# A change to a kernel

A Trainium2 kernel in raw Bass. Each change is traced through the code before it is run; then its result is given, and at the end why.

## The inputs

From the reference program:

~~~python
kernel_name = 'mk_gps_d1_gnn_r8_198a88'
~~~

The reference program's inputs, by name, type and shape:

~~~text
x: float32 [6250, 256]
src: int32 [206250]
dst: int32 [206250]
edge_attr_16: float32 [206250, 16]
L0_gnn_W1: float32 [256, 256]
L0_gnn_b1: float32 [256]
L0_gnn_W2: float32 [256, 256]
L0_gnn_b2: float32 [256]
L0_gnn_eps: float32 [1]
L0_mix_Wq: float32 [256, 256]
L0_mix_Wkv: float32 [512, 256]
L0_mix_Wproj: float32 [256, 256]
L0_mix_bproj: float32 [256]
L0_ffn_W_ih: float32 [1024, 256]
L0_ffn_W_hh: float32 [1024, 256]
L0_ffn_b_ih: float32 [1024]
L0_ffn_b_hh: float32 [1024]
L0_ffn_W_lin: float32 [2, 256]
L0_ffn_b_lin: float32 [2]
L0_ffn_fw_att: float32 [1, 256]
L0_ffn_bw_att: float32 [1, 256]
~~~

## The kernel

This version passes the check below. Parts that the changes do not touch are left out, as marked.

~~~python
from contextlib import ExitStack
import concourse.bass as bass
from concourse import mybir
F32 = mybir.dt.float32
BF16 = mybir.dt.bfloat16
I32 = mybir.dt.int32
ALU = mybir.AluOpType
ACT = mybir.ActivationFunctionType
AX = mybir.AxisListType.X
ds = bass.ds
P = 128
N, D = 6250, 256
E = 206250
TP = 125
NT = N // TP
BN = 250
NB = N // BN
EPS = 1e-5
XCH = 5
XT = NT // XCH
EB = 2048
EJ = EB // P
NS = -(-E // EB)
ETAIL = E - (NS - 1) * EB
WIN = 128
WSHIFT = 7
G4 = 4 * D
LS = 50
CH = N // LS
HC = 2 * CH
TOL2 = float(2.0 ** -16) ** 2
COUNT_FROM_ONE = ("m_mm", "pj_ps", "step_done", "pool_tick", "xt_A", "xt_agg", "pj_act", "h_v", "so_act", "k_v", "q_v",
                  "mix_st", "pass_mm", "pre_st0", "pre_st1", "pre_used0", "pre_used1")
BIG = 12800
def build(nc, a, out):
    x, src, dst = a["x"], a["src"], a["dst"]
    xn_d = nc.dram_tensor("xn_rows", (N + 1, D), F32).ap()
    mix_d = nc.dram_tensor("x_plus_mix", (NB, P, 2 * BN), F32).ap()
    pre_d = nc.dram_tensor("gates_of_x", (LS, P, 4 * HC), F32).ap()
    win_d = nc.dram_tensor("windows", (NS, 2), I32).ap()
    with ExitStack() as ctx:
        def sb(name, cols, dt=F32, parts=P):
            return ctx.enter_context(nc.sbuf_tensor(name, [parts, cols], dt))
        def sem(name):
            return ctx.enter_context(nc.semaphore(name))
        bufA, bufB, bufC = sb("bufA", BIG), sb("bufB", BIG), sb("bufC", BIG)
        x_rows = bufA[0:TP, 0:NT * D].rearrange("p (t d) -> p t d", d=D)
        xnT = bufA[:, 0:2 * N].rearrange("p (c n) -> p c n", c=2)
        ls_in = bufA[:, 0:LS * HC].rearrange("p (t c j) -> p t c j", c=2, j=CH)
        cum = bufA[:, 0:2 * (N + 1)].rearrange("p (c n) -> p c n", c=2)
        raw_ih = bufB[:, 0:8 * D].rearrange("p (m d) -> p m d", d=D)
        raw_hh = bufB[:, 8 * D:16 * D].rearrange("p (m d) -> p m d", d=D)
        raw_q = bufB[:, 16 * D:18 * D].rearrange("p (m d) -> p m d", d=D)
        raw_kv = bufB[:, 18 * D:22 * D].rearrange("p (m d) -> p m d", d=D)
        raw_p = bufB[:, 22 * D:24 * D].rearrange("p (m d) -> p m d", d=D)
        agg = bufB[:, :].rearrange("p (c n) -> p c n", c=2)
        hs = bufB[:, 0:(LS + 1) * HC].rearrange("p (t c j) -> p t c j", c=2, j=CH)
        pre_out = [bufB[:, 256 + v * 4 * HC:256 + (v + 1) * 4 * HC].rearrange("p (g n) -> p g n", g=4) for v in range(2)]
        pre_in = [bufA[:, v * 4 * HC:(v + 1) * 4 * HC].rearrange("p (g n) -> p g n", g=4) for v in range(2)]
        dst_i = bufC[0:NS, 0:EB].bitcast(I32)
        src_i = bufC[0:NS, EB:2 * EB].bitcast(I32)
        dst_f = bufC[0:NS, 2 * EB:3 * EB]
        src_f = bufC[0:NS, 3 * EB:4 * EB]
        gath = bufC[:, 0:2 * EJ * D].rearrange("p (u j d) -> p u j d", u=2, d=D)
        onehot = bufC[:, 2 * EJ * D:2 * EJ * D + EJ * WIN].rearrange("p (j w) -> p j w", w=WIN)
        x1T = bufC[:, 0:2 * N].rearrange("p (c n) -> p c n", c=2)
        wih, whh = sb("wih", 2 * G4), sb("whh", 2 * G4)
        wq, wk, wv, wp = (sb(n, 2 * D) for n in ("wq", "wk", "wv", "wp"))
        wihv, whhv = (w[:, :].rearrange("p (k o) -> p k o", k=2) for w in (wih, whh))
        wqv, wkv, wvv, wpv = (w[:, :].rearrange("p (k o) -> p k o", k=2) for w in (wq, wk, wv, wp))
        rel_buf = sb("rel_buf", EJ * NS)
        relT = rel_buf[:, :].rearrange("p (j s) -> p j s", j=EJ)
        w1v, w2v = (rel_buf[:, v * 2 * D:(v + 1) * 2 * D].rearrange("p (k o) -> p k o", k=2) for v in range(2))
        src_buf = sb("src_buf", EJ * NS, I32)
        srcT = src_buf[:, :].rearrange("p (j s) -> p j s", j=EJ)
        whb = [src_buf[:, c * G4 // 2:(c + 1) * G4 // 2].bitcast(BF16) for c in range(2)]
        idx = sb("idx", 2 * EJ, I32)[:, :].rearrange("p (u j) -> p u j", u=2)
        ident = sb("ident", P)
        iota_f, pass_off = sb("iota_f", WIN), sb("pass_off", N // WIN + 2)
        ones = sb("ones", P)
# ... lines 81 to 95 left out
        eps_ln = sb("eps_ln", 1)
        mn, mx = sb("mn", 1), sb("mx", 1)
        win_i = sb("win_i", 4, I32)
        win_row = sb("win_row", 2 * NS, I32, 1)
        tick = sb("tick", 32)
        ctxb = sb("ctxb", 2 * P)[:, :].rearrange("p (a n) -> p a n", a=2)
        ksb = sb("ksb", 2 * P)[:, :].rearrange("p (a n) -> p a n", a=2)
        worst, good, flag = sb("worst", 1), sb("good", 1), sb("flag", 1, I32)
        scr = sb("scr", 3072)
        bias_f = scr[0:8, 0:4 * P].rearrange("p (a n) -> p a n", a=4)
        iota_i = scr[:, 512:512 + WIN].bitcast(I32)
        pass_i = scr[:, 768:768 + N // WIN + 2].bitcast(I32)
        zrow = scr[0:1, 1024:1024 + D]
        xr_s = [scr[0:TP, u * 256:u * 256 + D] for u in range(2)]
# ... lines 110 to 119 left out
        rs = wp[:, 0:BN]
        tg_c = [scr[:, 512 * v:512 * v + 2 * HC].rearrange("p (a n) -> p a n", a=2) for v in (0, 1)]
        s_if = scr[:, 1024:1024 + 2 * HC].rearrange("p (a n) -> p a n", a=2)
        s_o, th = scr[:, 1536:1536 + HC], scr[:, 1536 + HC:1536 + 2 * HC]
        prod = scr[:, 2048:2048 + 2 * HC].rearrange("p (a n) -> p a n", a=2)
        init_c = scr[:, 2560:2560 + HC].rearrange("p (c j) -> p c j", c=2)
        h_low = scr[:, 2816:2816 + HC].bitcast(BF16).rearrange("p (u c j) -> p u c j", u=2, c=2)
        pre_kept = [[w[:, 0:2 * HC].rearrange("p (g n) -> p g n", g=2) for w in pair] for pair in ((wq, wk), (wv, wp))]
        dif = src_buf[:, G4:G4 + 4 * (CH - 1)].bitcast(F32).rearrange("p (a j) -> p a j", a=4)
        lg0, gsel = [scr[:, v * BN:(v + 1) * BN] for v in range(2)], scr[:, 512:512 + BN]
        suf, res = part[2:4], part[4:6]
        outs = [w[0:TP, :].rearrange("p (t d) -> p t d", d=D) for w in (wq, wk)]
        psum = ctx.enter_context(nc.psum_tensor("psum", [P, 8, 512], F32))
        def bank(b, c=2, w=BN, parts=P):
            return psum[0:parts, b, 0:c * w].rearrange("p (c n) -> p c n", c=c)
        S = {n: sem(n) for n in (
            "ld_edges", "ld_w", "ld_w12", "ld_small", "ld_bias", "src_filled", "ident_ok", "const_ok", "const_v",
            "edge_v", "rel_ok", "win_st", "win_ok", "tr_ps", "tr_sb", "ln_v", "ln_std", "ln_r", "std_act", "eps_v", "xn_ok", "xn_st", "filled",
            "bias_v", "bias_mv", "agg_zero",
            "idx_ok", "pool_tick", "gat0", "gat1", "oh_ok", "pass_mm", "agg_v", "step_done",
            "xr_ld0", "xr_ld1", "xt_ps", "xt_agg", "xt_slot", "xt_A", "k_ps", "k_neg", "k_act", "q_neg", "k_v", "m_mm",
            "ctx_sb", "ctx_z", "ctx_ps", "ctx_v",
            "q_ps", "q_act", "q_v", "nd_ps", "nd_v", "pj_ps", "pj_act", "mix_st", "x2_ld0", "x2_ld1",
            "y1_ps", "y1_act", "mx_ld0", "mx_ld1", "y2_ps", "x1_v", "mean_ps", "xc_v", "sq_act", "var_ps", "var_v", "xs_v",
            "st_v", "g_mm", "i_mm", "f_mm", "o_mm", "si_act", "sf_act", "so_act", "prod_v", "c_v", "th_act", "h_v",
            "sw_d", "sw_v", "cnt_mm", "flag_v", "w_low", "pre_mm", "kept_v", "pre_st0", "pre_st1", "pre_ld0", "pre_ld1", "pre_used0", "pre_used1",
            "pe_swept", "lin_v", "lg_mm", "lg_act", "lg_g", "lg_v", "cum_v", "suf_act", "t_v", "out_mm", "out_act", "out_st0", "out_st1")}
        ld_x = [sem(f"ld_x{q}") for q in range(XCH)]
        groups = []
        for g in range(EJ // 4):
            groups.append(([dst_f[:, (4 * g + j) * P:(4 * g + j + 1) * P] for j in range(4)], NS,
                           relT[:, 4 * g:4 * g + 4, :], "edge"))
        for g in range(EJ // 4):
            groups.append(([src_f[:, (4 * g + j) * P:(4 * g + j + 1) * P] for j in range(4)], NS,
                           srcT[:, 4 * g:4 * g + 4, :], "edge"))
        for raw, m0, w in ((raw_kv, 0, wkv), (raw_kv, 2, wvv), (raw_q, 0, wqv), (raw_p, 0, wpv)):
            groups.append(([raw[:, m0 + m, k * P:(k + 1) * P] for k in range(2) for m in range(2)], P,
                           w[:, :, :].rearrange("p k (m o) -> p (k m) o", m=2), "w"))
        for raw, w in ((raw_ih, wihv), (raw_hh, whhv)):
            for k in range(2):
                for mg in range(2):
                    groups.append(([raw[:, 4 * mg + m, k * P:(k + 1) * P] for m in range(4)], P,
                                   w[:, k, mg * 512:(mg + 1) * 512].rearrange("p (m o) -> p m o", m=4), "w"))
        def gnn_schedule(e, step):
            with e.Fori(0, NT // 2) as i:
                for u in range(2):
                    step(2 * i + u, u, "tile", 2 * i + u)
            step(None, None, "context", None)
            with e.Fori(0, (NB - 1) // 2) as i:
                for v in range(2):
                    step(NT + 4 * i + 2 * v, 0, "block", 2 * i + v, v)
                    step(NT + 4 * i + 2 * v + 1, 1, None, None)
            step(NT + 2 * NB - 2, 0, "block", NB - 1, 0)
            for s in range(NT + 2 * NB - 1, NS):
                step(s, s % 2, None, None)
        GATE_ORDER = (2, 0, 1, 3)
        def skewed(e, iteration, stages):
            first = stages + 1
            for i in range(first):
                iteration(i, i % 2)
            pairs = (NB - first) // 2
            with e.Fori(0, pairs) as r:
                for u in range(2):
                    iteration(first + 2 * r + u, (first + u) % 2, inner=True)
            for i in range(first + 2 * pairs, NB + stages - 1):
                iteration(i, i % 2)
        block = ctx.enter_context(nc.Block())
        @block.sync
        def _(sp):
            sp.dma_start(dst_i[0:NS - 1, :], dst[0:(NS - 1) * EB].rearrange("(s e) -> s e", e=EB)).then_inc(S["ld_edges"], 16)
            sp.dma_start(dst_i[NS - 1:NS, 0:ETAIL], dst[(NS - 1) * EB:E].rearrange("(s e) -> s e", s=1)).then_inc(S["ld_edges"], 16)
            sp.dma_start(dst_i[NS - 1:NS, ETAIL:EB], dst[E - (EB - ETAIL):E].rearrange("(s e) -> s e", s=1)).then_inc(S["ld_edges"], 16)
            sp.wait_ge(S["src_filled"], 1)
            sp.dma_start(src_i[0:NS - 1, :], src[0:(NS - 1) * EB].rearrange("(s e) -> s e", e=EB)).then_inc(S["ld_edges"], 16)
            sp.dma_start(src_i[NS - 1:NS, 0:ETAIL], src[(NS - 1) * EB:E].rearrange("(s e) -> s e", s=1)).then_inc(S["ld_edges"], 16)
            for q in range(XCH):
                sp.dma_start(x_rows[:, q * XT:(q + 1) * XT, :],
                             x[q * XT * TP:(q + 1) * XT * TP, :].rearrange("(t p) d -> p t d", p=TP)).then_inc(ld_x[q], 16)
            sp.wait_ge(S["edge_v"], 6)
            sp.dma_start(win_d, win_i[0:NS, 0:2]).then_inc(S["win_st"], 16)
            sp.wait_ge(S["filled"], 3)
            sp.dma_start(xn_d[N:N + 1, :], zrow[0:1, :]).then_inc(S["xn_st"], 16)
            sp.wait_ge(S["win_st"], 16)
            sp.dma_start(win_row[0:1, :], win_d.rearrange("(a s) c -> a (s c)", a=1)).then_inc(S["win_ok"], 16)
            for q in range(XCH):
                sp.wait_ge(S["xn_ok"], q + 1)
                sp.dma_start(xn_d[q * XT * TP:(q + 1) * XT * TP, :].rearrange("(t p) d -> p t d", p=TP),
                             x_rows[:, q * XT:(q + 1) * XT, :]).then_inc(S["xn_st"], 16)
            sp.wait_ge(S["bias_v"], 6)
            sp.wait_ge(S["const_ok"], 3)
            for k in range(3):
                sp.dma_start(bias24[8 * k:8 * k + 8, :], bias_b[:, k, :]).then_inc(S["bias_mv"], 16)
                if k:
                    sp.dma_start(sel24[8 * k:8 * k + 8, :], sel24[0:8, :]).then_inc(S["bias_mv"], 16)
            sp.wait_ge(S["xn_st"], 16 * (XCH + 1))
            def step(s, u, what, b, v=0):
                if what == "tile":
                    sp.wait_ge(S["m_mm"], 1 + b)
                    sp.dma_start(xr_s[u], xn_d[ds(b * TP, TP), :]).then_inc(S[f"xr_ld{u}"], 16)
                if what == "block":
                    sp.wait_ge(S["pj_ps"], 1 + b)
                    sp.dma_start(x2[v],
                                 x[ds(b * BN, BN), :].rearrange("(t p) d -> p t d", p=TP)).then_inc(S[f"x2_ld{v}"], 16)
                    sp.wait_ge(S["pj_act"], 1 + b + 1)
                    sp.dma_start(mix_d[ds(b, 1), :, :].rearrange("b p n -> p (b n)"),
                                 mixo[:, :]).then_inc(S["mix_st"], 16)
            gnn_schedule(sp, step)
            sp.wait_ge(S["step_done"], 1 + NS + 1)
            sp.dma_start(w1v, a["L0_gnn_W1"].rearrange("(k p) o -> p k o", p=P)).then_inc(S["ld_w12"], 16)
            sp.dma_start(w2v, a["L0_gnn_W2"].rearrange("(k p) o -> p k o", p=P)).then_inc(S["ld_w12"], 16)
            sp.wait_ge(S["mix_st"], 1 + 16 * NB)
            def tail(i, par, inner=False):
                if inner or i < NB:
                    if inner or i >= 2:
                        sp.wait_ge(S["x1_v"], 2 * (i - 1))
                    sp.dma_start(mixi[par], mix_d[ds(i, 1), :, :].rearrange("b p (c n) -> p (b c) n", c=2)).then_inc(S[f"mx_ld{par}"], 16)
# ... lines 236 to 246 left out
            def store(i, par):
                sp.wait_ge(S["out_act"], i + 1)
                sp.dma_start(out[ds(i * BN, BN), :].rearrange("(t p) d -> p t d", p=TP), outs[par]).then_inc(S[f"out_st{par}"], 16)
# ... lines 250 to 256 left out
        def _(pool):
            pool.wait_ge(S["filled"], 3)
            pool.affine_select(out=ident[:, :], in_=ident[:, :], compare_op=ALU.not_equal, fill=1.0, base=0,
                               pattern=[[-1, P]], channel_multiplier=1).then_inc(S["ident_ok"], 1)
# ... lines 261 to 265 left out
            pool.affine_select(out=sel24[0:8, :].rearrange("p (q j) -> p q j", q=8),
                               in_=sel24[0:8, :].rearrange("p (q j) -> p q j", q=8), compare_op=ALU.not_equal,
                               fill=1.0, base=0, pattern=[[-1, 8], [0, CH]], channel_multiplier=1).then_inc(S["const_ok"], 1)
            pool.dma_start(raw_kv, a["L0_mix_Wkv"].rearrange("(m p) d -> p m d", p=P)).then_inc(S["ld_w"], 16)
            pool.dma_start(raw_q, a["L0_mix_Wq"].rearrange("(m p) d -> p m d", p=P)).then_inc(S["ld_w"], 16)
            pool.dma_start(raw_p, a["L0_mix_Wproj"].rearrange("(m p) d -> p m d", p=P)).then_inc(S["ld_w"], 16)
            pool.dma_start(raw_ih, a["L0_ffn_W_ih"].rearrange("(m p) d -> p m d", p=P)).then_inc(S["ld_w"], 16)
            pool.dma_start(raw_hh, a["L0_ffn_W_hh"].rearrange("(m p) d -> p m d", p=P)).then_inc(S["ld_w"], 16)
            pool.dma_start(eps_c, a["L0_gnn_eps"].partition_broadcast(P)).then_inc(S["ld_small"], 16)
            pool.dma_start(blc, a["L0_ffn_b_lin"].partition_broadcast(P)).then_inc(S["ld_small"], 16)
            with nc.allow_non_contiguous_dma(reason="six vectors of 256 elements, onto the partitions"):
                for c, name in ((b1c, "L0_gnn_b1"), (b2c, "L0_gnn_b2"), (bpc, "L0_mix_bproj")):
                    pool.dma_start(c, a[name].rearrange("(m p) -> p m", p=P)).then_inc(S["ld_small"], 16)
                for c, name in ((fwc, "L0_ffn_fw_att"), (bwc, "L0_ffn_bw_att")):
                    pool.dma_start(c, a[name].rearrange("a (m p) -> p (a m)", p=P)).then_inc(S["ld_small"], 16)
                pool.dma_start(lin_c[:, :], a["L0_ffn_W_lin"].rearrange("l (k p) -> p (l k)", p=P)).then_inc(S["ld_small"], 16)
            for m in range(8):
                for k, name in enumerate(("L0_ffn_b_ih", "L0_ffn_b_hh")):
                    pool.dma_start(bias_f[m:m + 1, k, :], a[name][m * P:(m + 1) * P].rearrange("(a n) -> a n", a=1)).then_inc(S["ld_bias"], 16)
            pool.wait_ge(S["xn_st"], 16 * (XCH + 1))
            pool.wait_ge(S["tr_sb"], 2 * EJ // 4)
            def step(s, u, what, b, v=0):
                if what == "context":
                    return
                first = isinstance(s, int) and s < 2
                if not first:
                    pool.wait_ge(S["step_done"], 1 + s)
                pool.wait_ge(S["pool_tick"], 1 + s)
                pool.tensor_copy(idx[:, u, :], srcT[:, :, ds(s, 1)].rearrange("p j s -> p (j s)")).then_inc(S["idx_ok"], 1)
                pool.wait_ge(S["idx_ok"], s + 1)
                pool.tensor_tensor(tick[0:1, 0:1], ones[0:1, 0:1], ones[0:1, 0:1], ALU.add
                                   ).then_inc(S["pool_tick"], 1)
                for j in range(EJ):
                    pool.indirect_dma_start(out=gath[:, u, j, :], out_offset=None, in_=xn_d,
                                            in_offset=bass.IndirectOffsetOnAxis(ap=idx[:, u, j:j + 1], axis=0)
                                            ).then_inc(S[f"gat{u}"], 16)
            gnn_schedule(pool, step)
            pool.wait_ge(S["step_done"], 1 + NS + 1)
            for c in range(2):
                pool.tensor_copy(whb[c], whhv[:, c, :]).then_inc(S["w_low"], 1)
        @block.tensor
        def _(pe):
            mm = pe.matmul
            pe.wait_ge(S["ident_ok"], 1)
            for n, (blocks, rows, _, kind) in enumerate(groups):
                if kind == "edge":
                    pe.wait_ge(S["rel_ok"], 1 if n < EJ // 4 else 2)
                else:
                    pe.wait_ge(S["ld_w"], 80)
                if n >= 4:
                    pe.wait_ge(S["tr_sb"], n - 3)
                for j, b in enumerate(blocks):
                    last = pe.transpose(psum[:, 4 + n % 4, j * P:j * P + rows], b, ident[0:rows, 0:rows])
                last.then_inc(S["tr_ps"], 1)
            ng = len(groups)
            pe.wait_ge(S["tr_sb"], ng)
            pe.wait_ge(S["win_ok"], 16)
            pe.wait_ge(S["agg_zero"], 1)
            passes = pe.alloc_register("pe_passes")
            pe.reg_mov(passes, 0)
            def step(s, u, what, b, v=0):
                if what == "context":
                    pe.wait_ge(S["ctx_sb"], 2)
                    for h in range(2):
                        for k in range(2):
                            mm(psum[:, 2, h * P:(h + 1) * P], MT[:, k * D + h * P:k * D + (h + 1) * P],
# ... lines 332 to 341 left out
                if what == "block":
# ... lines 343 to 347 left out
                    last.then_inc(S["q_ps"], 1)
                pe.wait_ge(S[f"gat{u}"], 8 * EJ * (s - u) + 16 * EJ)
                n = pe.value_load(win_row[0:1, ds(s * 2 + 1, 1)], min_val=1, max_val=NT)
                p0 = pe.snap(passes)
                with pe.Fori(0, n) as k:
                    pe.wait_ge(S["oh_ok"], p0 + k + 1)
                    for h in range(2):
                        for j in range(EJ):
                            last = mm(psum[:, 0, h * WIN:(h + 1) * WIN], gath[:, u, j, h * P:(h + 1) * P],
                                      onehot[:, j, :], start=(j == 0), stop=(j == EJ - 1))
                    last.then_inc(S["pass_mm"], 1)
                pe.reg_add(passes, p0, n)
# ... lines 360 to 389 left out
            pe.wait_ge(S["ld_w12"], 32)
            pe.wait_ge(S["step_done"], 1 + NS + 1)
            pe.wait_ge(S["const_v"], 2)
            def tail(i, par, inner=False):
# ... lines 394 to 420 left out
                if ok(3):
                    b, q = i - 3, 1 - par
                    pe.wait_ge(S["sq_act"], b + 1)
                    if inner or b >= 2:
                        pe.wait_ge(S["std_act"], b - 1)
                    for k in range(2):
                        last = mm(psum[:, 6 + q, 0:BN], inv_d[:, :], sq[q][:, k, :], start=(k == 0), stop=(k == 1))
# ... lines 428 to 432 left out
            def gate_bank(u, m):
                return psum[:, 4 * u + m // 2, (m % 2) * CH:(m % 2 + 1) * CH]
            def project(t, u):
                for g in GATE_ORDER:
                    mm(psum[:, 4 * u + g, 0:HC], bias24[:, :], sel24[:, g * HC:(g + 1) * HC],
                       start=True, stop=False, skip_group_check=True)
                    for m in (2 * g, 2 * g + 1):
                        for c in range(2):
                            last = mm(gate_bank(u, m), wihv[:, c, m * P:(m + 1) * P],
                                      ls_in[:, ds(t, 1), c, :].rearrange("p t j -> p (t j)"),
                                      start=False, stop=False, skip_group_check=True)
                    last.then_inc(S["pre_mm"], 1)
            def put_back(gates, u):
                for g in GATE_ORDER:
                    last = mm(psum[:, 4 * u + g, 0:HC], ident[:, :], gates[g], start=True, stop=False, skip_group_check=True)
                return last
            def recur(weights, h, u, gates, done):
                for m in gates:
                    for c in range(2):
                        last = mm(gate_bank(u, m), weights[c][:, m * P:(m + 1) * P], h[c],
                                  start=False, stop=(c == 1), skip_group_check=True)
                last.then_inc(done, 1)
            def first_step(t, u):
                h = [h_low[:, u, c, :] for c in range(2)]
                pe.wait_ge(S["h_v"], 1 + t)
                pe.wait_ge(S["kept_v"], 4 * t + 1)
                recur(whb, h, u, (4, 5), S["g_mm"])
                pe.wait_ge(S["kept_v"], 4 * t + 2)
                recur(whb, h, u, (0, 1), S["i_mm"])
                pe.wait_ge(S["kept_v"], 4 * t + 3)
                recur(whb, h, u, (2, 3), S["f_mm"])
                pe.wait_ge(S["kept_v"], 4 * t + 4)
                recur(whb, h, u, (6, 7), S["o_mm"])
                pe.wait_ge(S["so_act"], 1 + t)
# ... lines 467 to 479 left out
            def time_step(done, t, u):
                h = [hs[:, ds(t, 1), c, :].rearrange("p t j -> p (t j)") for c in range(2)]
                weights = [whhv[:, c, :] for c in range(2)]
                pe.wait_ge(S["h_v"], 1 + done)
                recur(weights, h, u, (4, 5), S["g_mm"])
                recur(weights, h, u, (0, 1), S["i_mm"])
                recur(weights, h, u, (2, 3), S["f_mm"])
                recur(weights, h, u, (6, 7), S["o_mm"])
                pe.wait_ge(S["so_act"], 1 + done)
# ... lines 489 to 513 left out
            def logits(i, par, first):
                if not first:
                    pe.wait_ge(S["lg_g"], i - 1)
                for l in range(2):
                    for k in range(2):
                        last = mm(psum[:, 6 + par, l * BN:(l + 1) * BN], lin_rep[:, 2 * l + k, :],
                                  hs[:, ds(2 * i + 1, 2), k, :], start=(k == 0), stop=(k == 1))
                last.then_inc(S["lg_mm"], 1)
# ... lines 522 to 527 left out
            def rows(i, par, first):
                pe.wait_ge(S["t_v"], 4 * i + 4)
                if not first:
                    pe.wait_ge(S["out_act"], i - 1)
                for t in range(2):
                    for c in range(2):
                        last = pe.transpose(psum[0:TP, par, t * D + c * P:t * D + (c + 1) * P],
                                            res[par][:, c, t * TP:(t + 1) * TP], ident[:, :])
                last.then_inc(S["out_mm"], 1)
            rows(0, 0, True)
            rows(1, 1, True)
            with pe.Fori(1, (NB - 1) // 2) as r:
                for u in range(2):
                    rows(2 * r + u, u, False)
            rows(NB - 1, 0, False)
        @block.scalar
        def _(act):
            fn = act.activation
            act.wait_ge(S["eps_v"], 1)
            for n, (blocks, rows, to, kind) in enumerate(groups):
                if n >= 8 and n % 2 == 0 and (n - 8) // 2 < XCH:
                    q = (n - 8) // 2
                    act.wait_ge(S["ln_v"], 2 * (q + 1))
                    fn(rstd[q % 2][0:TP, :], mv[q % 2][0:TP, :].rearrange("p (t c) -> p t c", c=2)[:, :, 1], ACT.Sqrt,
                       bias=eps_ln[0:TP, :]).then_inc(S["ln_std"], 1)
                act.wait_ge(S["tr_ps"], n + 1)
                fn(to, psum[:, 4 + n % 4, :].rearrange("p (j n) -> p j n", j=4)[:, :, 0:rows], ACT.Copy).then_inc(S["tr_sb"], 1)
            act.wait_ge(S["ld_small"], 128)
            def elu_parts(e, r, z, negated, done, b):
                fn(e, z, ACT.Relu, scale=-1.0).then_inc(S[negated], 1)
                fn(r, z, ACT.Relu)
                act.wait_ge(S[negated], b + 1)
                fn(e, e, ACT.Exp, scale=-1.0).then_inc(S[done], 1)
            def step(s, u, what, b, v=0):
                if what == "tile":
                    act.wait_ge(S["xt_ps"], b + 1)
                    act.wait_ge(S["xt_agg"], 1 + b)
                    fn(xt_s[u], bank(2 + u, 2, TP), ACT.Copy).then_inc(S["xt_slot"], 1)
                    act.wait_ge(S["xt_slot"], b + 1)
                    fn(xnT[:, :, ds(b * TP, TP)], xt_s[u], ACT.Copy).then_inc(S["xt_A"], 1)
                    act.wait_ge(S["k_ps"], b + 1)
                    act.wait_ge(S["k_v"], 1 + b)
                    elu_parts(k_e, k_r, psum[0:TP, 4 + u, 0:D], "k_neg", "k_act", b)
                if what == "block":
                    act.wait_ge(S["q_ps"], b + 1)
                    act.wait_ge(S["q_v"], 1 + b)
                    elu_parts(part[0], part[1], bank(2), "q_neg", "q_act", b)
                    act.wait_ge(S["pj_ps"], 1 + b + 1)
                    act.wait_ge(S["mix_st"], 1 + b * 16)
                    for m in range(2):
                        last = fn(mixo[:, m * BN:(m + 1) * BN], bank(5)[:, m, :], ACT.Identity, bias=bpc[:, m:m + 1])
                    last.then_inc(S["pj_act"], 1)
            gnn_schedule(act, step)
            def tail(i, par, inner=False):
# ... lines 582 to 594 left out
                if ok(3):
                    b, q = i - 3, 1 - par
                    act.wait_ge(S["var_ps"], b + 1)
                    if inner or b >= 2:
                        act.wait_ge(S["var_v"], b - 1)
                    fn(sd[q], psum[:, 6 + q, 0:BN], ACT.Sqrt, bias=eps_ln[:, :]).then_inc(S["std_act"], 1)
            skewed(act, tail, 4)
            act.wait_ge(S["st_v"], 4)
            def time_step(now, u):
                act.wait_ge(S["g_mm"], now)
                fn(tg_c[u][:, 0, :], psum[:, 4 * u + 2, 0:HC], ACT.Tanh)
                act.wait_ge(S["i_mm"], now)
                fn(s_if[:, 0, :], psum[:, 4 * u, 0:HC], ACT.Sigmoid).then_inc(S["si_act"], 1)
                act.wait_ge(S["f_mm"], now)
                fn(s_if[:, 1, :], psum[:, 4 * u + 1, 0:HC], ACT.Sigmoid).then_inc(S["sf_act"], 1)
                act.wait_ge(S["o_mm"], now)
                fn(s_o[:, :], psum[:, 4 * u + 3, 0:HC], ACT.Sigmoid).then_inc(S["so_act"], 1)
                act.wait_ge(S["c_v"], now)
                fn(th[:, :], tg_c[1 - u][:, 1, :], ACT.Tanh).then_inc(S["th_act"], 1)
# ... lines 614 to 637 left out
            def logits(i, par, first):
                act.wait_ge(S["lg_mm"], i + 1)
                if not first:
                    act.wait_ge(S["lg_g"], i - 1)
                fn(lg0[par], psum[:, 6 + par, 0:BN], ACT.Identity, bias=blc[:, 0:1]).then_inc(S["lg_act"], 1)
# ... lines 643 to 649 left out
            def suffix(i, par):
                if not isinstance(i, int) or i >= 2:
                    act.wait_ge(S["t_v"], 4 * i - 4)
                for c in range(2):
                    last = fn(suf[par][:, c, :], cum[:, c, ds(i * BN + 1, BN)], ACT.Identity, bias=tbw[:, c:c + 1],
                              scale=nbw[:, c:c + 1])
                last.then_inc(S["suf_act"], 1)
            def rows_out(i, par):
                act.wait_ge(S["out_mm"], i + 1)
                if not isinstance(i, int) or i >= 2:
                    act.wait_ge(S[f"out_st{par}"], 8 * (i - par))
                fn(outs[par], psum[0:TP, par, :].rearrange("p (t d) -> p t d", t=2), ACT.Copy).then_inc(S["out_act"], 1)
# ... lines 662 to 665 left out
            with act.Fori(0, (NB - 3) // 2) as r:
                for u in range(2):
                    suffix(2 * r + u + 3, 1 - u)
                    rows_out(2 * r + u + 2, u)
            rows_out(NB - 1, (NB - 1) % 2)
        @block.vector
        def _(dve):
            tt, ts, stt = dve.tensor_tensor, dve.tensor_scalar, dve.scalar_tensor_tensor
            dve.memset(eps_ln[:, :], EPS).then_inc(S["eps_v"], 1)
            for c, n in enumerate(COUNT_FROM_ONE, 8):
                dve.memset(tick[0:1, c:c + 1], 0.0).then_inc(S[n], 1)
            dve.memset(src_i[96:NS, :], N).then_inc(S["src_filled"], 1)
            dve.memset(ident[:, :], 0.0).then_inc(S["filled"], 1)
            dve.memset(sel24[0:8, :], 0.0).then_inc(S["filled"], 1)
            dve.memset(ones[:, :], 1.0)
            dve.memset(zrow, 0.0).then_inc(S["filled"], 1)
            dve.wait_ge(S["ld_edges"], 80)
            dve.tensor_copy(dst_f, dst_i).then_inc(S["edge_v"], 1)
            dve.wait_ge(S["edge_v"], 1)
            dve.tensor_reduce(mn[0:NS, :], dst_f, AX, ALU.min)
            dve.tensor_reduce(mx[0:NS, :], dst_f, AX, ALU.max).then_inc(S["edge_v"], 1)
            dve.wait_ge(S["edge_v"], 2)
            dve.tensor_copy(win_i[0:NS, 0:1], mn[0:NS, :]).then_inc(S["edge_v"], 1)
            tt(win_i[0:NS, 2:3], mx[0:NS, :], mn[0:NS, :], ALU.subtract).then_inc(S["edge_v"], 1)
            dve.wait_ge(S["edge_v"], 4)
            ts(win_i[0:NS, 3:4], win_i[0:NS, 2:3], WSHIFT, None, ALU.arith_shift_right).then_inc(S["edge_v"], 1)
            ts(dst_f, dst_f, mn[0:NS, 0:1], None, ALU.subtract).then_inc(S["rel_ok"], 1)
            dve.wait_ge(S["edge_v"], 5)
            ts(win_i[0:NS, 1:2], win_i[0:NS, 3:4], 1.0, None, ALU.add).then_inc(S["edge_v"], 1)
            dve.tensor_copy(src_f, src_i).then_inc(S["rel_ok"], 1)
            def row_stats(q):
                dve.wait_ge(ld_x[q], 16)
                for t in range(XT):
                    last = dve.bn_stats(stats[0:TP, 6 * t:6 * t + 6], x_rows[:, q * XT + t, :])
                last.then_inc(S["ln_v"], 1)
                dve.wait_ge(S["ln_v"], 2 * q + 1)
                for t in range(XT):
                    last = dve.bn_aggr(mv[q % 2][0:TP, 2 * t:2 * t + 2], stats[0:TP, 6 * t:6 * t + 6])
                last.then_inc(S["ln_v"], 1)
                dve.wait_ge(S["ln_v"], 2 * q + 2)
            def row_norm(q):
                dve.wait_ge(S["ln_std"], q + 1)
                dve.reciprocal(rstd[q % 2][0:TP, :], rstd[q % 2][0:TP, :]).then_inc(S["ln_r"], 1)
                dve.wait_ge(S["ln_r"], q + 1)
                for t in range(XT):
                    last = ts(x_rows[:, q * XT + t, :], x_rows[:, q * XT + t, :], mv[q % 2][0:TP, 2 * t:2 * t + 1],
                              rstd[q % 2][0:TP, t:t + 1], ALU.subtract, ALU.mult)
                last.then_inc(S["xn_ok"], 1)
                dve.wait_ge(S["xn_ok"], q + 1)
            row_stats(0)
            for q in range(XCH):
                if q + 1 < XCH:
                    row_stats(q + 1)
                row_norm(q)
            dve.wait_ge(S["const_ok"], 3)
            dve.wait_ge(S["ld_small"], 128)
            dve.tensor_copy(iota_f[:, :], iota_i[:, :])
            dve.tensor_copy(pass_off[:, :], pass_i[:, :])
            dve.memset(inv_d[:, :], 1.0 / D)
            ts(eps1, eps_c, 1.0, None, ALU.add).then_inc(S["const_v"], 1)
            ts(nbw[:, :], bwc, -1.0, None, ALU.mult).then_inc(S["const_v"], 1)
            dve.wait_ge(S["const_v"], 2)
            dve.wait_ge(S["ld_bias"], 256)
            tt(bias_f[:, 2, :], bias_f[:, 0, :], bias_f[:, 1, :], ALU.add).then_inc(S["bias_v"], 1)
            dve.wait_ge(S["bias_v"], 1)
            dve.tensor_copy(bias_b[:, 0, :], bias_f[:, 2, :]).then_inc(S["bias_v"], 1)
            dve.wait_ge(S["bias_v"], 2)
            tt(bias_f[:, 3, :], bias_f[:, 2, :], bias_b[:, 0, :], ALU.subtract).then_inc(S["bias_v"], 1)
            dve.wait_ge(S["bias_v"], 3)
            dve.tensor_copy(bias_b[:, 1, :], bias_f[:, 3, :]).then_inc(S["bias_v"], 1)
            dve.wait_ge(S["bias_v"], 4)
            tt(bias_f[:, 2, :], bias_f[:, 3, :], bias_b[:, 1, :], ALU.subtract).then_inc(S["bias_v"], 1)
            dve.wait_ge(S["bias_v"], 5)
            dve.tensor_copy(bias_b[:, 2, :], bias_f[:, 2, :]).then_inc(S["bias_v"], 1)
            dve.wait_ge(S["tr_sb"], len(groups))
            dve.memset(psum[:, 6:8, :], 0.0)
            dve.memset(bufB[:, :], 0.0).then_inc(S["agg_zero"], 1)
            dve.wait_ge(S["agg_zero"], 1)
            dve.wait_ge(S["win_ok"], 16)
            passes = dve.alloc_register("dve_passes")
            dve.reg_mov(passes, 0)
            def step(s, u, what, b, v=0):
                if what == "context":
                    dve.wait_ge(S["m_mm"], 1 + NT)
                    dve.tensor_copy(MT[:, :], psum[:, 6, :]).then_inc(S["ctx_sb"], 1)
                    dve.tensor_copy(ksum[:, :], psum[:, 7, 0:D]).then_inc(S["ctx_sb"], 1)
                    dve.memset(ctxb[:, :, :], 0.0).then_inc(S["ctx_z"], 1)
                    dve.memset(ksb[:, :, :], 0.0).then_inc(S["ctx_z"], 1)
                    dve.wait_ge(S["ctx_z"], 2)
                    dve.wait_ge(S["ctx_ps"], 1)
                    for h in range(2):
                        for g in range(4):
                            q = slice(32 * g, 32 * g + 32)
                            dve.tensor_copy(ctxb[q, h, q], psum[q, 2, h * P + 32 * g:h * P + 32 * g + 32])
                            last = dve.tensor_copy(ksb[q, h, q], psum[q, 3, h * P + 32 * g:h * P + 32 * g + 32])
                    last.then_inc(S["ctx_v"], 1)
                    return
                base = dve.value_load(win_row[0:1, ds(s * 2, 1)], min_val=0, max_val=N - 1)
                n = dve.value_load(win_row[0:1, ds(s * 2 + 1, 1)], min_val=1, max_val=NT)
                p0 = dve.snap(passes)
                with dve.Fori(0, n) as k:
                    dve.wait_ge(S["pass_mm"], 1 + p0 + k)
                    stt(onehot, relT[:, :, ds(s, 1)].broadcast_to([P, EJ, WIN]), pass_off[:, ds(k, 1)],
                        iota_f[:, :].unsqueeze(1).broadcast_to([P, EJ, WIN]), ALU.subtract, ALU.is_equal).then_inc(S["oh_ok"], 1)
                    dve.wait_ge(S["pass_mm"], 1 + p0 + k + 1)
                    at = nc.s_assert_within(base + k * WIN, 0, N - 1,
                                            skip_runtime_bounds_check_because="it is at most the largest of dst")
                    w = agg[:, :, ds(at, WIN)]
                    tt(w, psum[:, 0, 0:2 * WIN].rearrange("p (c w) -> p c w", c=2), w, ALU.add).then_inc(S["agg_v"], 1)
                    dve.wait_ge(S["agg_v"], p0 + k + 1)
                dve.reg_add(passes, p0, n)
                dve.wait_ge(S["step_done"], 1 + s + 1)
                dve.memset(tick[0:1, 2:3], 0.0).then_inc(S["step_done"], 1)
                if what == "tile":
                    dve.wait_ge(S["xt_slot"], b + 1)
                    w = agg[:, :, ds(b * TP, TP)]
                    stt(w, xt_s[u], eps1, w, ALU.mult, ALU.add).then_inc(S["xt_agg"], 1)
                    dve.wait_ge(S["k_act"], b + 1)
                    tt(k_s[u], k_e, k_r, ALU.add).then_inc(S["k_v"], 1)
                    dve.wait_ge(S["xt_agg"], 1 + b + 2)
                if what == "block":
                    dve.wait_ge(S["q_act"], b + 1)
                    dve.wait_ge(S["mix_st"], 1 + b * 16)
                    tt(part[2], part[0], part[1], ALU.add).then_inc(S["q_v"], 1)
                    dve.wait_ge(S["nd_ps"], b + 1)
                    ts(rec, bank(4), 1e-6, None, ALU.max).then_inc(S["nd_v"], 1)
                    dve.wait_ge(S["nd_v"], 3 * b + 1)
                    dve.reciprocal(rec, rec).then_inc(S["nd_v"], 1)
                    dve.wait_ge(S["nd_v"], 3 * b + 2)
                    tt(part[3], bank(3), rec, ALU.mult).then_inc(S["nd_v"], 1)
            dve.memset(tick[0:1, 3:4], 0.0).then_inc(S["xt_agg"], 1)
            dve.memset(tick[0:1, 4:5], 0.0).then_inc(S["xt_A"], 1)
            dve.memset(tick[0:1, 5:6], 0.0).then_inc(S["step_done"], 1)
            gnn_schedule(dve, step)
            def tail(i, par, inner=False):
                ok = lambda s: inner or 0 <= i - s < NB
                if ok(1):
# ... lines 803 to 805 left out
                    for m in range(2):
                        stt(x1T[:, m, ds(b * BN, BN)], bank(2 + q)[:, m, :], b2c[:, m:m + 1], mixi[q][:, m, :],
                            ALU.add, ALU.add).then_inc(S["x1_v"], 1)
                if ok(2):
                    b, q = i - 2, par
                    dve.wait_ge(S["mean_ps"], b + 1)
                    if inner or b >= 2:
                        dve.wait_ge(S["xs_v"], b - 1)
                        dve.wait_ge(S["sq_act"], b - 1)
                    tt(xc[q], x1T[:, :, ds(b * BN, BN)], psum[:, 4 + q, 0:BN].unsqueeze(1).broadcast_to([P, 2, BN]),
                       ALU.subtract).then_inc(S["xc_v"], 1)
                if ok(3):
                    b, q = i - 3, 1 - par
                    dve.wait_ge(S["std_act"], b + 1)
                    dve.reciprocal(rs, sd[q]).then_inc(S["var_v"], 1)
                    dve.wait_ge(S["var_v"], b + 1)
                    for c in range(2):
                        last = tt(ls_in[:, 0:LS, c, ds(b * (BN // LS), BN // LS)].rearrange("p t j -> p j t"),
                                  xc[q][:, c, :].rearrange("p (j t) -> p j t", t=LS),
                                  rs.rearrange("p (j t) -> p j t", t=LS), ALU.mult)
# ... lines 826 to 837 left out
            def time_step(now, u, h, gate_o, tanh_c):
                dve.wait_ge(S["si_act"], now)
                tt(prod[:, 0, :], s_if[:, 0, :], tg_c[u][:, 0, :], ALU.mult)
                dve.wait_ge(S["sf_act"], now)
                tt(prod[:, 1, :], s_if[:, 1, :], tg_c[u][:, 1, :], ALU.mult).then_inc(S["prod_v"], 1)
                dve.wait_ge(S["prod_v"], now)
                tt(tg_c[1 - u][:, 1, :], prod[:, 0, :], prod[:, 1, :], ALU.add).then_inc(S["c_v"], 1)
                dve.wait_ge(S["th_act"], now)
                tt(h, gate_o, tanh_c, ALU.mult).then_inc(S["h_v"], 1)
            def keep(t, u, to):
                for j, g in enumerate(GATE_ORDER):
                    dve.wait_ge(S["pre_mm"], 4 * t + j + 1)
                    dve.tensor_copy(to[g], psum[:, 4 * u + g, 0:HC]).then_inc(S["kept_v"], 1)
            def first_step(t, u):
                time_step(t + 1, u, h_low[:, 1 - u, :, :].rearrange("p c j -> p (c j)"), s_o[:, :], th[:, :])
# ... lines 853 to 879 left out
            with dve.While(lambda: dve.snap(go) > dve.snap(k_r_)):
# ... lines 881 to 887 left out
                cN = tg_c[0][:, 1, :].rearrange("p (c j) -> p c j", c=2)
                tt(dif[:, 0:2, :], hs[:, LS, :, 0:CH - 1], hs[:, 0, :, 1:CH], ALU.subtract)
                tt(dif[:, 2:4, :], cN[:, :, 0:CH - 1], init_c[:, :, 1:CH], ALU.subtract).then_inc(S["sw_d"], 1)
                dve.wait_ge(S["sw_d"], kv * 6 + 1)
                tt(dif[:, :, :], dif[:, :, :], dif[:, :, :], ALU.mult).then_inc(S["sw_d"], 1)
                dve.tensor_copy(init_c[:, :, 1:CH], cN[:, :, 0:CH - 1]).then_inc(S["sw_d"], 1)
                dve.tensor_copy(hs[:, 0, :, 1:CH], hs[:, LS, :, 0:CH - 1]).then_inc(S["sw_d"], 1)
                dve.wait_ge(S["sw_d"], kv * 6 + 4)
                dve.tensor_reduce(worst[:, :], dif[:, :, :].rearrange("p a j -> p (a j)"), AX, ALU.max).then_inc(S["sw_d"], 1)
                dve.tensor_copy(cN, init_c[:, :, :]).then_inc(S["sw_d"], 1)
                dve.wait_ge(S["sw_d"], kv * 6 + 6)
                ts(good[:, :], worst[:, :], TOL2, None, ALU.is_le).then_inc(S["sw_v"], 1)
                dve.wait_ge(S["cnt_mm"], kv + 1)
                ts(flag[0:1, :], psum[0:1, 4, 0:1], P - 0.5, float(CH), ALU.is_lt, ALU.mult).then_inc(S["flag_v"], 1)
                dve.wait_ge(S["flag_v"], kv + 1)
                dve.reg_add(k_r_, kv, 1)
# ... lines 904 to 907 left out
            def gate(i, par, first):
                dve.wait_ge(S["lg_act"], i + 1)
                stt(gsel[:, :], psum[:, 6 + par, BN:2 * BN], blc[:, 1:2], lg0[par], ALU.add, ALU.is_gt).then_inc(S["lg_g"], 1)
                dve.wait_ge(S["lg_g"], i + 1)
                for c in range(2):
                    last = tt(cum[:, c, 1:N + 1].rearrange("p (j t) -> p t j", t=LS)[:, ds(2 * i, 2), :],
                              hs[:, ds(2 * i + 1, 2), c, :], gsel[:, :].rearrange("p (t j) -> p t j", t=2), ALU.mult)
                last.then_inc(S["lg_v"], 1)
                dve.wait_ge(S["lg_v"], i + 1)
# ... lines 917 to 920 left out
            for c in range(2):
                dve.tensor_tensor_scan(cum[:, c, 1:N + 1], ones[:, 0:1].broadcast_to([P, N]), cum[:, c, 1:N + 1], 0.0,
                                       ALU.mult, ALU.add).then_inc(S["cum_v"], 1)
            dve.wait_ge(S["cum_v"], 3)
            for c in range(2):
                ts(tbw[:, c:c + 1], cum[:, c, N:N + 1], bwc[:, c:c + 1], None, ALU.mult).then_inc(S["cum_v"], 1)
            def results(i, par, first):
                if not first:
                    dve.wait_ge(S["out_mm"], i - 1)
                for c in range(2):
                    last = stt(res[par][:, c, :].rearrange("p (j t) -> p j t", t=LS),
                               hs[:, 1:LS + 1, c, ds(i * (BN // LS), BN // LS)].rearrange("p t j -> p j t"), 2.0,
                               x1T[:, c, ds(i * BN, BN)].rearrange("p (j t) -> p j t", t=LS), ALU.mult, ALU.add)
                last.then_inc(S["t_v"], 1)
                dve.wait_ge(S["t_v"], 4 * i + 1)
                for c in range(2):
                    stt(res[par][:, c, :], cum[:, c, ds(i * BN, BN)], fwc[:, c:c + 1], res[par][:, c, :],
                        ALU.mult, ALU.add).then_inc(S["t_v"], 1)
                dve.wait_ge(S["t_v"], 4 * i + 3)
                dve.wait_ge(S["suf_act"], i + 1)
                tt(res[par], res[par], suf[par], ALU.add).then_inc(S["t_v"], 1)
            results(0, 0, True)
            results(1, 1, True)
# ... lines 944 to 947 left out
_INS = ["x", "src", "dst", "L0_gnn_W1", "L0_gnn_b1", "L0_gnn_W2", "L0_gnn_b2", "L0_gnn_eps",
        "L0_mix_Wq", "L0_mix_Wkv", "L0_mix_Wproj", "L0_mix_bproj", "L0_ffn_W_ih", "L0_ffn_W_hh", "L0_ffn_b_ih",
        "L0_ffn_b_hh", "L0_ffn_W_lin", "L0_ffn_b_lin", "L0_ffn_fw_att", "L0_ffn_bw_att"]
def kernel(**inputs):
# ... lines 952 to 957 left out
    for name in _INS:
        v = _np.ascontiguousarray(inputs[name])
        arrays[f"in_{name}_dram"] = v
        aps[name] = nc.dram_tensor(f"in_{name}_dram", v.shape, _mybir.dt.from_np(v.dtype), kind="ExternalInput").ap()
    out = nc.dram_tensor("out_0_dram", (N, D), _mybir.dt.float32, kind="ExternalOutput").ap()
# ... lines 963 to 966 left out
~~~

## The check

Each version is built for the chip and then run in the instruction-level simulator with its race detector on. The run must end, and the outputs must be finite and agree with the reference within bounds. A version can fail by a data race, a semaphore race, a deadlock, NaN or inf, wrong values, a read of memory that it has not written, or a refusal by the build. The simulator fills memory that was never written with NaN and refuses most reads of bytes that still belong to an earlier tile.

## Change 1, to the kernel above

~~~diff
--- before.py
+++ after.py
@@ -134,7 +134,7 @@
             return psum[0:parts, b, 0:c * w].rearrange("p (c n) -> p c n", c=c)
         S = {n: sem(n) for n in (
             "ld_edges", "ld_w", "ld_w12", "ld_small", "ld_bias", "src_filled", "ident_ok", "const_ok", "const_v",
-            "edge_v", "rel_ok", "win_st", "win_ok", "tr_ps", "tr_sb", "ln_v", "ln_std", "ln_r", "std_act", "eps_v", "xn_ok", "xn_st", "filled",
+            "edge_v", "rel_ok", "src_ok", "win_st", "win_ok", "tr_ps", "tr_sb", "ln_v", "ln_std", "ln_r", "std_act", "eps_v", "xn_ok", "xn_st", "filled",
             "bias_v", "bias_mv", "agg_zero",
             "idx_ok", "pool_tick", "gat0", "gat1", "oh_ok", "pass_mm", "agg_v", "step_done",
             "xr_ld0", "xr_ld1", "xt_ps", "xt_agg", "xt_slot", "xt_A", "k_ps", "k_neg", "k_act", "q_neg", "k_v", "m_mm",
@@ -147,11 +147,8 @@
         ld_x = [sem(f"ld_x{q}") for q in range(XCH)]
         groups = []
         for g in range(EJ // 4):
-            groups.append(([dst_f[:, (4 * g + j) * P:(4 * g + j + 1) * P] for j in range(4)], NS,
-                           relT[:, 4 * g:4 * g + 4, :], "edge"))
-        for g in range(EJ // 4):
             groups.append(([src_f[:, (4 * g + j) * P:(4 * g + j + 1) * P] for j in range(4)], NS,
-                           srcT[:, 4 * g:4 * g + 4, :], "edge"))
+                           srcT[:, 4 * g:4 * g + 4, :], "src"))
         for raw, m0, w in ((raw_kv, 0, wkv), (raw_kv, 2, wvv), (raw_q, 0, wqv), (raw_p, 0, wpv)):
             groups.append(([raw[:, m0 + m, k * P:(k + 1) * P] for k in range(2) for m in range(2)], P,
                            w[:, :, :].rearrange("p k (m o) -> p (k m) o", m=2), "w"))
@@ -160,6 +157,9 @@
                 for mg in range(2):
                     groups.append(([raw[:, 4 * mg + m, k * P:(k + 1) * P] for m in range(4)], P,
                                    w[:, k, mg * 512:(mg + 1) * 512].rearrange("p (m o) -> p m o", m=4), "w"))
+        for g in range(EJ // 4):
+            groups.append(([dst_f[:, (4 * g + j) * P:(4 * g + j + 1) * P] for j in range(4)], NS,
+                           relT[:, 4 * g:4 * g + 4, :], "dst"))
         def gnn_schedule(e, step):
             with e.Fori(0, NT // 2) as i:
                 for u in range(2):
@@ -195,16 +195,16 @@
             for q in range(XCH):
                 sp.dma_start(x_rows[:, q * XT:(q + 1) * XT, :],
                              x[q * XT * TP:(q + 1) * XT * TP, :].rearrange("(t p) d -> p t d", p=TP)).then_inc(ld_x[q], 16)
-            sp.wait_ge(S["edge_v"], 6)
-            sp.dma_start(win_d, win_i[0:NS, 0:2]).then_inc(S["win_st"], 16)
             sp.wait_ge(S["filled"], 3)
             sp.dma_start(xn_d[N:N + 1, :], zrow[0:1, :]).then_inc(S["xn_st"], 16)
-            sp.wait_ge(S["win_st"], 16)
-            sp.dma_start(win_row[0:1, :], win_d.rearrange("(a s) c -> a (s c)", a=1)).then_inc(S["win_ok"], 16)
             for q in range(XCH):
                 sp.wait_ge(S["xn_ok"], q + 1)
                 sp.dma_start(xn_d[q * XT * TP:(q + 1) * XT * TP, :].rearrange("(t p) d -> p t d", p=TP),
                              x_rows[:, q * XT:(q + 1) * XT, :]).then_inc(S["xn_st"], 16)
+            sp.wait_ge(S["edge_v"], 6)
+            sp.dma_start(win_d, win_i[0:NS, 0:2]).then_inc(S["win_st"], 16)
+            sp.wait_ge(S["win_st"], 16)
+            sp.dma_start(win_row[0:1, :], win_d.rearrange("(a s) c -> a (s c)", a=1)).then_inc(S["win_ok"], 16)
             sp.wait_ge(S["bias_v"], 6)
             sp.wait_ge(S["const_ok"], 3)
             for k in range(3):
@@ -283,7 +283,7 @@
                 for k, name in enumerate(("L0_ffn_b_ih", "L0_ffn_b_hh")):
                     pool.dma_start(bias_f[m:m + 1, k, :], a[name][m * P:(m + 1) * P].rearrange("(a n) -> a n", a=1)).then_inc(S["ld_bias"], 16)
             pool.wait_ge(S["xn_st"], 16 * (XCH + 1))
-            pool.wait_ge(S["tr_sb"], 2 * EJ // 4)
+            pool.wait_ge(S["tr_sb"], EJ // 4)
             def step(s, u, what, b, v=0):
                 if what == "context":
                     return
@@ -308,10 +308,10 @@
             mm = pe.matmul
             pe.wait_ge(S["ident_ok"], 1)
             for n, (blocks, rows, _, kind) in enumerate(groups):
-                if kind == "edge":
-                    pe.wait_ge(S["rel_ok"], 1 if n < EJ // 4 else 2)
+                if kind == "w":
+                    pe.wait_ge(S["ld_w"], 80)
                 else:
-                    pe.wait_ge(S["ld_w"], 80)
+                    pe.wait_ge(S["src_ok" if kind == "src" else "rel_ok"], 1)
                 if n >= 4:
                     pe.wait_ge(S["tr_sb"], n - 3)
                 for j, b in enumerate(blocks):
@@ -545,8 +545,8 @@
             fn = act.activation
             act.wait_ge(S["eps_v"], 1)
             for n, (blocks, rows, to, kind) in enumerate(groups):
-                if n >= 8 and n % 2 == 0 and (n - 8) // 2 < XCH:
-                    q = (n - 8) // 2
+                if n >= 4 and n % 2 == 0 and (n - 4) // 2 < XCH:
+                    q = (n - 4) // 2
                     act.wait_ge(S["ln_v"], 2 * (q + 1))
                     fn(rstd[q % 2][0:TP, :], mv[q % 2][0:TP, :].rearrange("p (t c) -> p t c", c=2)[:, :, 1], ACT.Sqrt,
                        bias=eps_ln[0:TP, :]).then_inc(S["ln_std"], 1)
@@ -680,19 +680,7 @@
             dve.memset(ones[:, :], 1.0)
             dve.memset(zrow, 0.0).then_inc(S["filled"], 1)
             dve.wait_ge(S["ld_edges"], 80)
-            dve.tensor_copy(dst_f, dst_i).then_inc(S["edge_v"], 1)
-            dve.wait_ge(S["edge_v"], 1)
-            dve.tensor_reduce(mn[0:NS, :], dst_f, AX, ALU.min)
-            dve.tensor_reduce(mx[0:NS, :], dst_f, AX, ALU.max).then_inc(S["edge_v"], 1)
-            dve.wait_ge(S["edge_v"], 2)
-            dve.tensor_copy(win_i[0:NS, 0:1], mn[0:NS, :]).then_inc(S["edge_v"], 1)
-            tt(win_i[0:NS, 2:3], mx[0:NS, :], mn[0:NS, :], ALU.subtract).then_inc(S["edge_v"], 1)
-            dve.wait_ge(S["edge_v"], 4)
-            ts(win_i[0:NS, 3:4], win_i[0:NS, 2:3], WSHIFT, None, ALU.arith_shift_right).then_inc(S["edge_v"], 1)
-            ts(dst_f, dst_f, mn[0:NS, 0:1], None, ALU.subtract).then_inc(S["rel_ok"], 1)
-            dve.wait_ge(S["edge_v"], 5)
-            ts(win_i[0:NS, 1:2], win_i[0:NS, 3:4], 1.0, None, ALU.add).then_inc(S["edge_v"], 1)
-            dve.tensor_copy(src_f, src_i).then_inc(S["rel_ok"], 1)
+            dve.tensor_copy(src_f, src_i).then_inc(S["src_ok"], 1)
             def row_stats(q):
                 dve.wait_ge(ld_x[q], 16)
                 for t in range(XT):
@@ -717,6 +705,18 @@
                 if q + 1 < XCH:
                     row_stats(q + 1)
                 row_norm(q)
+            dve.tensor_copy(dst_f, dst_i).then_inc(S["edge_v"], 1)
+            dve.wait_ge(S["edge_v"], 1)
+            dve.tensor_reduce(mn[0:NS, :], dst_f, AX, ALU.min)
+            dve.tensor_reduce(mx[0:NS, :], dst_f, AX, ALU.max).then_inc(S["edge_v"], 1)
+            dve.wait_ge(S["edge_v"], 2)
+            dve.tensor_copy(win_i[0:NS, 0:1], mn[0:NS, :]).then_inc(S["edge_v"], 1)
+            tt(win_i[0:NS, 2:3], mx[0:NS, :], mn[0:NS, :], ALU.subtract).then_inc(S["edge_v"], 1)
+            dve.wait_ge(S["edge_v"], 4)
+            ts(win_i[0:NS, 3:4], win_i[0:NS, 2:3], WSHIFT, None, ALU.arith_shift_right).then_inc(S["edge_v"], 1)
+            ts(dst_f, dst_f, mn[0:NS, 0:1], None, ALU.subtract).then_inc(S["rel_ok"], 1)
+            dve.wait_ge(S["edge_v"], 5)
+            ts(win_i[0:NS, 1:2], win_i[0:NS, 3:4], 1.0, None, ALU.add).then_inc(S["edge_v"], 1)
             dve.wait_ge(S["const_ok"], 3)
             dve.wait_ge(S["ld_small"], 128)
             dve.tensor_copy(iota_f[:, :], iota_i[:, :])
~~~

### Trace

1. The diff, in order.
 - Semaphore table: adds `src_ok`.
 - `groups`: `EJ = 2048/128 = 16`, so `EJ // 4 = 4`. Old order was dst 0-3, src 4-7, weights 8-19. New order is src 0-3 (kind "src"), weights 4-15, dst 16-19 (kind "dst").
 - SP: the `win_d` store and the `win_row` load move below the five `xn_d` stores.
 - Pool: the wait before the gathers goes from `tr_sb >= 8` to `tr_sb >= 4`.
 - PE: "w" waits `ld_w`, "src" waits `src_ok`, "dst" waits `rel_ok`, each edge wait with value 1.
 - ACT: the five Sqrt insertions move from n = 8,10,12,14,16 to n = 4,6,8,10,12.
 - DVE: the whole dst chain moves from before `row_stats(0)` to after the last `row_norm`; `src_f` is copied first, incrementing `src_ok`.

2. Group count. Src 4, then four weight groups (kv, v, q, p), then 2*2*2 = 8 for ih/hh, then dst 4: total 20, as before. `dve.wait_ge(S["tr_sb"], len(groups))` and `pe.wait_ge(S["tr_sb"], ng)` still mean every transpose has been copied out. PE uses bank `4 + n % 4` and from n = 4 waits `tr_sb >= n - 3`: n = 4 waits 1, n = 16 waits 13, n = 19 waits 16. Each wait covers the copy that last read that bank. Closed.

3. Does the new interleaving of ACT and DVE deadlock? ACT at n = 4 waits `ln_v >= 2`, given by `row_stats(0)`, which needs only `ld_x[0]` and earlier DVE work. At n = 6 it waits 4, from `row_stats(1)`, which runs before `row_norm(0)`. At n = 8 it waits 6, from `row_stats(2)`, which follows `row_norm(0)`; that needs `ln_std >= 1`, given at n = 4. At n = 12 it waits 10, from `row_stats(4)`, after `row_norm(2)`, needing `ln_std >= 3` from n = 8. DVE then finishes `row_norm(4)` with `ln_std` 5 from n = 12. The dst chain follows and raises `rel_ok`, which PE first needs at n = 16. PE's weight groups need `ld_w` from Pool, issued before Pool's blocking waits. No cycle.

4. SP order. The five `xn_ok` waits need steps already shown to proceed. Then `edge_v >= 6` is met: copy 1, max 2, `win_i` column 0 gives 3, the difference 4, the shift 5, the plus-one 6. `win_st` and `win_ok` follow. DVE needs `win_ok` only after `agg_zero`, and its bias chain does not wait for SP. No cycle here either. `zrow` is still behind `filled >= 3`.

5. Same-engine ordering in the moved dst chain. The Trainium skill states that DVE's pipeline flush does not make a read after a write on that engine safe. Each dependency in the chain carries its wait: `edge_v` 1 before the reductions, 2 before the reads of `mn`/`mx`, 4 before the shift, 5 before the plus-one. `ts(dst_f, dst_f, mn...)` follows `edge_v` 4. The chain moved whole, with its waits. `dst_i` and `src_i` are both behind `ld_edges >= 80`, five DMAs of 16.

6. Is `src_f` safe on PE? `src_ok` is raised by the copy that writes it, and PE waits for that before n = 0. Only one increment exists and the wait is 1. `srcT` is complete at `tr_sb >= 4`, since ACT increments in order n = 0..3. So Pool's read of `srcT` is covered by the reduced wait.

7. What else did `tr_sb >= 8` protect? The gathers write `gath = bufC[:, 0:2 * EJ * D]`, columns 0 to 8191 on 128 partitions. Slot u = 0 is columns 0-4095; slot u = 1 is 4096-8191. With EB = 2048, `dst_i` is 0-2047, `src_i` 2048-4095, `dst_f` 4096-6143 and `src_f` 6144-8191, on NS = 101 partitions. So slot 0 lies over `dst_i` and `src_i`, slot 1 over `dst_f` and `src_f`. Under the old order, eight transposes done implied that all four views were dead. Under the new order four transposes done says only that `src_f`, and therefore `src_i`, is finished with.

8. Slot 1: can step s = 1 overwrite `dst_f` before PE reads it in groups 16-19? In `gnn_schedule` the tile loop is a `Fori`, so `s = 2*i + u` is a loop value and `first` is expected false; then Pool waits `step_done >= 1 + s`, that is 2 for s = 1. `step_done` is in `COUNT_FROM_ONE` (start 1), and gets its second count from `dve.memset(tick[0:1, 5:6], 0.0)`. That memset follows `dve.wait_ge(S["tr_sb"], len(groups))`, value 20. All dst transposes have been copied out by then, so slot 1 is closed by that chain.

9. Slot 0: what holds back s = 0? Its waits are `xn_st >= 96`, `tr_sb >= 4`, `step_done >= 1`, `pool_tick >= 1`, then its own `idx_ok`. The counts from one are met by the DVE memsets at the very start. `xn_st` reaches 96 with the zero row and five stores; the last store is behind `xn_ok >= 5`, raised by the last `ts` of `row_norm(4)`.

10. The reader of `dst_i` is now `dve.tensor_copy(dst_f, dst_i).then_inc(S["edge_v"], 1)`, which stands after `row_norm(4)`. Its completion is signalled through `edge_v`, and later through `rel_ok` to PE and `tr_sb` 17-20. None of these reaches Pool before s = 0. `xn_ok` 5 is raised before the copy is issued, so the path through SP and `xn_st` orders only work before the copy.

11. Could another wait connect them? SP waits `edge_v >= 6` only after issuing the fifth store, and Pool does not wait on `win_st` or `win_ok`. Pool's visible earlier waits, such as `filled`, concern early constants. The omitted Pool lines 261-265 stand amid the constant setup before the weight loads; a wait there on the late dst chain would block the loads PE needs for n = 4, and hence `row_norm`, so it cannot supply this order.

12. The conflicting pair in numbers: `gath[:, 0, j, :]` for j = 0..7 writes columns 0-2047 on all partitions while DVE may still be reading `dst_i[0:101, 0:2048]`. In time the copy likely wins, since the last `xn_d` store costs about 2 µs of fixed DMA latency before Pool proceeds. That is a duration and not a semaphore; if the copy were late, dst values would be replaced by feature bits.

13. Remaining places. `bufB` raw weights are cleared only after `tr_sb` 20. PSUM banks 6-7 are zeroed after the same wait. `rel_buf` is reused for `w1v` only after the last step. `rstd[q % 2]` is rewritten for q = 2 only after `ln_v` 6, behind `row_norm(0)`. These hold.

14. Weighing: no deadlock, build or count fault was found. The one fault is the step-0 gather into `bufC` columns 0-2047, which nothing orders after the moved DVE read of `dst_i`; it exists on every run as an unordered pair, even if timing keeps the values right. The forecast is a report of a data race between the gather's write and the DVE copy.

Verdict before the run: it fails with a data race (chance of passing: 9 in 100).

### Result

The version failed with a data race.

~~~text
RaceCondition: Single-core race (core 0)
WRITE(bufC) without proper synchronization with prior op READ(bufC) which is DVE instruction #180, but this WRITE is only synchronized with DVE instructions through #179. The current op is SDMA packets on SWDGE queue 0 (qPoolDynamic) engines 0,1,2,3,4,5,6,7,8,9,10,11,12,13,14,15 (#29 on engine 0).
Prior Instruction I-3169 : DVE TensorCopy wait:S[xn_ok]>=5 out=[dt.float32@bufC_set+4096:[[12800, 101], [1, 2048]]] in=[dt.int32@bufC_set:[[12800, 101], [1, 2048]]]  update:S[edge_v]++1
Current Instruction I-327 :  PL DMACopy out=[dt.float32@bufC_set:[[12800, 128], [1, 256]]] in=[dt.float32@xn_rows_set:[[256, 6251], [1, 256]], dt.int32@idx_set:[[32, 128], [1, 1]], R[Pool_last_index_325]] queue=qPoolDynamic mode=Copy oob_is_err=True cce_op=AluOpType.bypass single_packet=False ant_dge_precooked=False  update:S[gat0]+=16
~~~

## Trying a fix

Steps 7 and 9 to 12 found it: DVE instruction #180 is the `dst_i` copy, waiting `xn_ok` >= 5; the write on `qPoolDynamic` incrementing `gat0` is a slot-0 gather, ordered only through #179. Pool needs that copy's completion, which `edge_v` 1 alone already signals.

~~~diff
--- before.py
+++ after.py
@@ -285,4 +285,5 @@
             pool.wait_ge(S["xn_st"], 16 * (XCH + 1))
             pool.wait_ge(S["tr_sb"], EJ // 4)
+            pool.wait_ge(S["edge_v"], 1)
             def step(s, u, what, b, v=0):
                 if what == "context":
~~~

The first `edge_v` increment comes from the copy that reads `dst_i`, so slot 0 is dead before any gather. Later `edge_v` increments follow DVE's own wait for 1, so the count is unambiguous. Pool's weight loads are already issued and the copy needs nothing from the gathers, so no cycle appears. Slot 1 stays behind `step_done` 2, after `tr_sb` 20. A second fault in left-out lines remains the main risk. Chance of passing: 91 in 100.

The patched version passed the check.

The run confirms that one wait on `edge_v` closes the reported pair and that no other fault shows; the patched version was not run on a chip. It cures the fault. The reordering is kept; given up is any overlap of step 0's gathers, and the index copy before them, with the copy of `dst_i`. The `dst_i` copy placed ahead of `row_stats(0)` would also come before `xn_ok` 5; that placement was not run.

## Why change 1 failed

The gather's overlapping write must be ordered after the DVE read, as the message demands, and between Pool's queue and DVE that takes a semaphore; the Trainium skill says that engines run in parallel and synchronize only through semaphores. Before the change, Pool's `tr_sb >= 8` carried that order: the count included the dst transposes, which follow the copy out of `dst_i`. Pool's `xn_st` wait carried it too: the copy then stood before `row_stats(0)`, so `xn_ok` 5 came after it. The regrouping with the cut count removed the first order, and the move of the chain, together with the move of SP's `edge_v >= 6` wait below the five `xn_d` stores, removed the second. On a chip the order would rest on timing alone; no run here shows a wrong value from it.

The trace in hindsight. Steps 7, 9 and 10 decided it, and they hold. Step 8 rested on `first` being expected false for a `Fori` value; the patched version adds nothing to its chain through the `tick[0:1, 5:6]` memset, and its run reported no race on slot 1. Step 11 reasoned about left-out Pool lines; the message settles that no wait there ordered the copy. The timing guess in step 12 remains not run. No second fault was named, and none showed.

To carry over. When a chain of work is moved later or a wait count is cut, list every buffer that the old waits proved dead, including the source of a conversion copy, and check each one that the gated write overlaps.
